# A change to a kernel

A Trainium2 kernel in raw Bass. Each change is traced through the code before it is run; then its result is given, and at the end why.

## The inputs

The reference program's inputs, by name, type and shape:

~~~text
x: float32 [16, 128, 256]
ctx_2048: float32 [16, 128, 256]
mask_BxSxS2_ff0: float32 [16, 128, 128]
g_xattn: float32 [4]
g_ffn: float32 [4]
L0_xattn_Wq: float32 [512, 256]
L0_xattn_Wk: float32 [256, 64]
L0_xattn_Wv: float32 [256, 64]
L0_xattn_Wsk: float32 [256, 64]
L0_xattn_Wsv: float32 [256, 64]
L0_xattn_Wo: float32 [256, 256]
L0_ffn_router_w: float32 [8, 256]
L0_ffn_w1: float32 [8, 256, 128]
L0_ffn_w2: float32 [8, 256, 128]
L0_ffn_w3: float32 [8, 128, 256]
L1_xattn_gamma: float32 []
L1_ffn_gate_w: float32 [8, 256]
L1_ffn_expert_w: float32 [8, 256, 256]
L1_ffn_expert_b: float32 [8, 256]
L2_xattn_wq: float32 [256, 256]
L2_xattn_bq: float32 [256]
L2_xattn_wk: float32 [256, 256]
L2_xattn_bk: float32 [256]
L2_xattn_wv: float32 [256, 256]
L2_xattn_bv: float32 [256]
L2_xattn_wo: float32 [256, 256]
L2_xattn_bo: float32 [256]
L2_ffn_factors: float32 [8, 256, 256]
L2_ffn_bias: float32 [256]
L3_ffn_w12: float32 [8, 256, 256]
L3_ffn_w3: float32 [8, 256, 128]
L3_ffn_router_w: float32 [8, 256]
L3_ffn_expert_bias: float32 [8]
L3_ffn_sw1: float32 [1024, 256]
L3_ffn_sw2: float32 [1024, 256]
L3_ffn_sw3: float32 [256, 1024]
~~~

## The kernel

This version passes the check below. Parts that the changes do not touch are left out, as marked.

~~~python
import numpy as np
from contextlib import ExitStack
import concourse.bass as bass
from concourse import mybir
F32 = mybir.dt.float32
BF16 = mybir.dt.bfloat16
F32R = mybir.dt.float32r
U32 = mybir.dt.uint32
ALU = mybir.AluOpType
ACT = mybir.ActivationFunctionType
AX = mybir.AxisListType
NB = 16
T = 128
C = 256
# ... lines 15 to 35 left out
    def __init__(self, sem, per, credit=0, base=0):
        self.sem, self.per, self.credit = sem, per, base + credit
        self.given = credit
    def at(self, item, k):
        return item * self.per + (k + self.credit)
def bass_program(nc, a, out, n_stages=8):
    ctx = ExitStack()
    with ctx:
        def sb(name, shape, dt=F32):
            return ctx.enter_context(nc.sbuf_tensor(name, shape, dt))
        def sem(name):
            return ctx.enter_context(nc.semaphore(name))
# ... lines 48 to 50 left out
        def bank(n, k=1):
            return psum[:, 512 * n:512 * (n + k)]
        x = sb("x", [128, NB, C])
        ident = sb("ident", [128, 128])
        identb = sb("identb", [128, 128], BF16)
        gates = sb("gates", [128, 9])
        loaded_x = [sem("loaded_x0"), sem("loaded_x1")]
        loaded_later = sem("loaded_later")
        loaded_c = sem("loaded_c")
        gates_ready = sem("gates_ready")
        x_done = Flag(sem("x_done"), 1)
        stats = sb("stats", [128, 4, 6])
        mv = sb("mv", [128, 4, 2])
        veps = sb("veps", [128, 4, 1])
        rstd = sb("rstd", [128, 4, 1])
        minus_half = sb("minus_half", [128, 1])
        xn = sb("xn", [128, 2, 2, C])
# ... lines 68 to 76 left out
        ext0 = sb("ext0", [128, 6144], BF16)
# ... lines 78 to 83 left out
        PT = sb("PT", [128, 12 * 512])
# ... lines 85 to 96 left out
        rden = sb("rden", [128, 512])
        bc_sb = sb("bc_sb", [128, 512])
# ... lines 99 to 124 left out
        dl = sb("dl", [128, 2, 1])
        th = sb("th", [128, 2, 8])
        wk = sb("wk", [128, 2, 2])
        den = sb("den", [128, 2, 1])
        oh = sb("oh", [128, 2, 2, TOP_E])
# ... lines 130 to 136 stand in the diff
        v_raw = sb("v_raw", [128, 2, 2 * 128])
# ... lines 138 to 145 stand in the diff
        gg = sb("gg", [128, 1])
        cnat = sb("cnat", [128, 2, C])
# ... lines 148 to 164 left out
        q_tmp = sb("q_tmp", [128, C])
# ... lines 166 to 181 left out
        def over(at, name, shape, dt=F32):
# ... lines 183 to 194 left out
        hTf = over(rden_at, "hTf", [128, 4, 2 * T])
        parts_at = here()
# ... lines 197 to 203 stand in the diff
        eb_split = Flag(sem("eb_split"), 5, 1)
        factors = PT[:, 2048:6144]
        fsum_ready = sem("fsum_ready")
        escr = nc.dram_tensor("escr", (3, TOP_E * C), BF16, kind="Internal").ap()
        kscr = nc.dram_tensor("kscr", (NB, 3, 128, C), BF16, kind="Internal").ap()
        qscr = nc.dram_tensor("qscr", (2, 3, 128, C), BF16, kind="Internal").ap()
# ... lines 210 to 215 left out
        def stage_flags(s, names, n_items=NB):
            for n, per, credit in names:
                count = NB // 2 if n[-1] in "01" else NB if (n, per, credit) in LN else n_items
                if (n, credit) not in shared:
                    shared[n, credit] = [sem(n + (f"_{credit}" if credit else "")), 0]
                entry = shared[n, credit]
                f[s, n] = Flag(entry[0], per, credit, entry[1])
                entry[1] += per * count
        given = set()
        def give(eng, keys):
            for key in keys:
                fl = f.get(key)
                if fl and fl.given and (key[1], fl.given) not in given:
                    given.add((key[1], fl.given))
                    eng.sem_inc(fl.sem, fl.given)
        LN = [("stats", 1, 0), ("mv", 1, 0), ("veps", 1, 0), ("rstd", 1, 0), ("xn", 1, 0)]
# ... lines 232 to 238 left out
        def ff_flags(s):
# ... lines 240 to 250 left out
            if s in (1, 7):
# ... lines 252 to 261 stand in the diff
                             ("mxT_psum", 1, 0), ("mxT", 1, 0), ("st", 1, 0), ("p", 2, 2), ("pv", 1, 0), ("pvc", 1, 0), ("pvT", 1, 0), ("rden", 1, 0), ("on", 1, 0),
                             ("oquant", 6, 0), ("oT_psum", 1, 0), ("oT", 1, 0), ("y", 1, 0), ("fin", 2, 0)])
        ff_flags(5)
        stage_flags(6, LN + [("w7_raw0", 16, 0), ("w7_raw1", 16, 0), ("w7_high", 1, 0), ("w7_low", 1, 0), ("ctx_loaded0", 16, 0), ("ctx_loaded1", 16, 0), ("rows_loaded0", 16, 0), ("rows_loaded1", 16, 0), ("s_psum", 1, 0), ("s", 1, 0), ("y", 1, 0)])
        ff_flags(7)
        ends[0] = (x_done.sem, NB)
# ... lines 268 to 270 left out
        for n, s in enumerate((2, 4, 6)):
            ends[s] = (x_done.sem, NB * (n + 2))
        block = ctx.enter_context(nc.Block())
        def plain(eng):
            eng.sem_inc(waited, 1)
# ... lines 276 to 286 left out
        def ln_stats(s, dve, b, slot, i4):
            F = lambda n: f[s, n]
            nc.vector.bn_stats(stats[:, i4], x[:, b]).then_inc(F("stats").sem, 1)
            dve.wait_ge(F("stats").sem, F("stats").at(b, 1))
            plain(dve)
            nc.vector.bn_aggr(mv[:, i4], stats[:, i4]).then_inc(F("mv").sem, 1)
        def ln_apply(s, dve, b, i4, out_):
            F = lambda n: f[s, n]
            dve.wait_ge(F("rstd").sem, F("rstd").at(b, 1))
            nc.vector.tensor_scalar(out_, x[:, b], mv[:, i4, 0:1], rstd[:, i4], ALU.subtract, ALU.mult).then_inc(F("xn").sem, 1)
        def rstd_step(st, pool):
            F = lambda n: f[st, n]
            def rs(b, s):
                pool.wait_ge(F("mv").sem, F("mv").at(b, 1))
                plain(pool)
                nc.gpsimd.tensor_scalar(veps[:, s], mv[:, s, 1:2], EPS_LN, None, ALU.add).then_inc(F("veps").sem, 1)
                pool.wait_ge(F("veps").sem, F("veps").at(b, 1))
                nc.gpsimd.tensor_tensor(rstd[:, s], veps[:, s], minus_half[:], ALU.pow).then_inc(F("rstd").sem, 1)
            return rs
        def pool_stage(st, pool):
            rs = rstd_step(st, pool)
# ... lines 308 to 311 left out
        def split3(V, eng, src, dst, res, fl, item, k0=0):
# ... lines 313 to 323 left out
        def pipeline(eng, first, body, last, ahead=1, n_items=NB):
            first()
            body(None, 0, ahead, 0, ahead // 2, 0)
            loops = (n_items - 1 - ahead) // 2
# ... lines 328 to 344 left out
        def s0_dve(dve):
            F = lambda n: f[0, n]
            V = nc.vector
            def wait(n, b, k):
                dve.wait_ge(F(n).sem, F(n).at(b, k))
# ... lines 350 to 365 left out
            def normalise(p):
                wait("pvT", p, 1)
                pv = bank(2).rearrange("p (m w) -> p m w", w=32)
                V.reciprocal(rden[:, 0:32].rearrange("p (m u) -> p m u", u=2), pv[:, :, 16:18]).then_inc(F("rden").sem, 1)
                wait("rden", p, 1)
                V.tensor_tensor(o_n[:].rearrange("p q h -> p (q h)").rearrange("p (m u d) -> p m u d", u=2, d=D0),
                                pv[:, :, 0:16].rearrange("p m (u d) -> p m u d", u=2),
                                rden[:, 0:32].rearrange("p (m u) -> p m u", u=2).unsqueeze(3).to_broadcast([128, 16, 2, D0]), ALU.mult).then_inc(F("on").sem, 1)
# ... lines 374 to 376 left out
            def maxima(b, k):
                fill = SCORE_FILLS[k]
                w, m, u0 = QUERY_WINDOWS[fill[0][0]][1], len(fill), 4 * fill[0][0] + fill[0][1]
                wait("sq", b, k + 1)
                src = bank(4, 2).rearrange("p (e c) -> p e c", e=2)[:, :, 0:m * w].rearrange("p e (j w) -> p e j w", w=w)
                V.tensor_reduce(mx0[:, u0:u0 + m].rearrange("p j e -> p e j"), src, axis=AX.X, op=ALU.max, negate=True).then_inc(F("mx").sem, 1)
# ... lines 383 to 386 left out
            def body(i, s, half_i):
                pp, b, n, m = i - 2, i, i + 1, i + 2
# ... lines 389 to 416 left out
                    V.tensor_copy(mxq0[:].rearrange("p b q -> p (b q)"), bank(4).bitcast(BF16)[:, 0:512]).then_inc(F("mxT").sem, 1)
# ... lines 418 to 421 left out
            def wait(n, b, k):
                act.wait_ge(F(n).sem, F(n).at(b, k))
# ... lines 424 to 462 left out
            def wait(n, b, k):
                pe.wait_ge(F(n).sem, F(n).at(b, k))
# ... lines 465 to 510 left out
                t.then_inc(F("sq").sem, 1)
# ... lines 512 to 528 left out
                t.then_inc(F("st").sem, 1)
# ... lines 530 to 596 left out
                    values(p, 1 - s, VALUE_TILES[2:6]).then_inc(F("pv").sem, 1)
# ... lines 598 to 604 left out
                    t.then_inc(F("mxT_psum").sem, 1)
# ... lines 606 to 612 left out
            def wait(n, b, k):
                pool.wait_ge(F(n).sem, F(n).at(b, k))
                plain(pool)
# ... lines 616 to 645 left out
            def body(i, s, half_i):
                b, n, m = i, i + 1, i + 2
                if among(m):
                    rs(m, s)
                if among(n):
                    k_split(n, 1 - s)
                if among(b):
                    place_values(b, s)
                    context(b, s, half_i)
# ... lines 655 to 659 left out
        def quant(dve, src, dst, sc, tmp, fl, item, k0, amax_done=False):
# ... lines 661 to 719 left out
                nc.vector.bn_aggr(mv[:, 2 * s + u], stats[:, 2 * s + u]).then_inc(F("mv").sem, 1)
# ... lines 721 to 725 left out
            pe.wait_ge(F("xn").sem, F("xn").at(2 * p + 1, 1))
# ... lines 727 to 852 left out
            def first():
                ff_front_pe(st, pe, 0, 0)
                router_pe(st, pe, 0, 0)
# ... lines 856 to 885 left out
            def first():
                if st == 1:
                    act.wait_ge(w_loaded[1], 16)
                    split_weights(0)
                    split_weights(1)
                ff_front_act(st, act, 0, 0)
                router_act(st, act, 0)
# ... lines 893 to 909 left out
        def glu_dve(st, dve):
# ... lines 911 to 925 left out
            def add(b, s, i):
                acc = F("acc")
                dve.wait_ge(F("y").sem, F("y").at(b, i + 1))
                if i > 0:
                    dve.wait_ge(acc.sem, acc.at(b, i))
                for u in range(2):
                    t = V.scalar_tensor_tensor(x[:, 2 * b + u], bank(4 + i % 2)[:, C * u:C * (u + 1)], cw[:, s, u, i:i + 1], x[:, 2 * b + u], ALU.mult, ALU.add)
                t.then_inc(acc.sem, 1)
            def first():
                ff_front_dve(st, dve, 0, 0)
                if st == 1:
                    split_weights(0)
                low_x(st, dve, 0, 0)
                if st == 1:
                    split_weights(1)
                for k in range(ROUTE_STEPS[st]):
                    router_step(st, dve, 0, 0, k)
# ... lines 943 to 984 left out
        def s3_pe(pe):
            F = lambda n: f[3, n]
            MM = nc.tensor.matmul
            def first():
                ff_front_pe(3, pe, 0, 0)
                router_pe(3, pe, 0, 0)
# ... lines 991 to 1012 left out
        def s3_act(act):
# ... lines 1014 to 1016 left out
            def first():
                for j in range(4):
                    if j == 1:
                        front(0, 0)
                    nc.scalar.copy(w3h[:, :, 512 * j:512 * (j + 1)], w3e[:, :, 512 * j:512 * (j + 1)]).then_inc(w3_high, 1)
            pipeline(act, first, lambda p, b, n, s, turn, turn_b: front(n, 1 - s) if n is not None else None, lambda p, s: None, n_items=NB // 2)
        def s3_dve(dve):
# ... lines 1024 to 1028 left out
            def first():
                ff_front_dve(3, dve, 0, 0)
                split_weights(0)
                low_x(3, dve, 0, 0)
                for k in range(ROUTE_STEPS[3]):
                    router_step(3, dve, 0, 0, k)
                for j in range(1, 4):
                    split_weights(j)
            def body(p, b, n, s, turn, turn_b):
# ... lines 1038 to 1041 left out
                for j in range(4):
                    dve.wait_ge(F("y").sem, F("y").at(b, j + 1))
                    for e in range(2):
                        for u in range(2):
# ... lines 1046 to 1048 left out
                            nc.vector.scalar_tensor_tensor(x[:, 2 * b + u], bank(2 + 2 * (j % 2) + u)[:, C * e:C * (e + 1)], cw[:, s, u, 2 * j + e:2 * j + e + 1],
                                                           x[:, 2 * b + u], ALU.mult, ALU.add).then_inc(acc.sem, 1)
# ... lines 1051 to 1061 left out
            def body(p, b, n, s, turn, turn_b):
                pe.wait_ge(F("xnT").sem, F("xnT").at(b, 1))
                if n is not None:
                    ff_front_pe(5, pe, n, 1 - s)
                pe.wait_ge(F("acc").sem, F("acc").at(b, -1))
                for u in range(2):
                    for c in range(NC):
                        t = nc.tensor.matmul(bank(2 + s)[:, C * u:C * (u + 1)], xnT[:, s, c, T * u:T * (u + 1)], fsum[:, c], start=(c == 0), stop=(c == NC - 1))
                t.then_inc(F("y").sem, 1)
# ... lines 1071 to 1075 left out
        def s5_dve(dve):
            F = lambda n: f[5, n]
            V = nc.vector
            def first():
                ff_front_dve(5, dve, 0, 0)
                ff_front_dve(5, dve, 1, 1)
            def body(p, b, n, s, turn, turn_b):
                xs = x[:, bass.ds(2 * b, 2)]
                V.tensor_tensor(xs, xs, fb[:].unsqueeze(1).to_broadcast([128, 2, C]), ALU.add).then_inc(F("bias").sem, 1)
# ... lines 1085 to 1087 left out
                dve.wait_ge(F("bias").sem, F("bias").at(b, 1))
                dve.wait_ge(F("y").sem, F("y").at(b, 1))
# ... lines 1090 to 1137 stand in the diff
            P.memset(tail[:, 0:816], 0.0).then_inc(v2_ready, 1)
# ... lines 1139 to 1264 stand in the diff
                sp.dma_start(ctxT[:, s], a["ctxT"][:, b]).then_inc(F(f"ctx_loaded{s}").sem, 16)
                sp.dma_start(msk[:, s, 0], a["mask"][:, b]).then_inc(F(f"msk_loaded{s}").sem, 16)
# ... lines 1267 to 1269 left out
            with sp.Fori(0, NB // 2 - 1) as i:
# ... lines 1271 to 1275 left out
        def s4_pool(pool):
            F = lambda n: f[4, n]
            P = nc.gpsimd
            rs = rstd_step(4, pool)
            def split(b, s, turn, wait=True):
                pool.wait_ge(F(f"msk_loaded{s}").sem, F(f"msk_loaded{s}").at(turn, 32))
                plain(pool)
                if wait:
                    pool.wait_ge(F("st").sem, F("st").at(b, -1))
                    plain(pool)
                P.tensor_copy(mskp[:, s, :, 0], msk[:, s]).then_inc(F("msk").sem, 1)
                pool.wait_ge(F("msk").sem, F("msk").at(b, 1))
                P.tensor_tensor(mskp[:, s, :, 1], msk[:, s], mskp[:, s, :, 0].bitcast(F32), ALU.subtract).then_inc(F("msk").sem, 1)
# ... lines 1289 to 1296 left out
        def s4_dve(dve):
            F = lambda n: f[4, n]
            V = nc.vector
            def wait(n, b, k):
                dve.wait_ge(F(n).sem, F(n).at(b, k))
            def quantise(b, s):
                wait("xn", b, 1)
                quant(dve, xn[:, s, 0], qx[:], qsc[:, s], qt_f[:], F("quant"), b, 0)
            def scale(b, s):
# ... lines 1306 to 1315 left out
            def finish(p):
                wait("pvT", p, 1)
                pv = bank(3).rearrange("p (h w) -> p h w", w=32)
                V.reciprocal(rden[:, 0:16].unsqueeze(2), pv[:, :, 16:17]).then_inc(F("rden").sem, 1)
# ... lines 1320 to 1322 left out
                                rden[:, 0:16].rearrange("p (r g) -> p r g", r=4).unsqueeze(3).to_broadcast([128, 4, 4, 16]), ALU.mult).then_inc(F("on").sem, 1)
# ... lines 1324 to 1335 left out
            def first():
                ln_stats(4, dve, 0, None, 0)
                ln_apply(4, dve, 0, 0, xn[:, 0, 0])
                quantise(0, 0)
                scale(0, 0)
# ... lines 1341 to 1345 left out
                    V.tensor_reduce(mx4[:, 8 * k:8 * k + 8], bank(4 + 2 * k, 2).rearrange("p (h l) -> p h l", h=8), axis=AX.X, op=ALU.max, negate=True).then_inc(F("mx").sem, 1)
# ... lines 1347 to 1351 left out
                V.tensor_copy(mxq4[0:48, :], bank(2).bitcast(BF16)[0:48, 0:128]).then_inc(F("mxT").sem, 1)
# ... lines 1353 to 1364 left out
        def s4_act(act):
            F = lambda n: f[4, n]
            A = nc.scalar
            def wait(n, b, k):
                act.wait_ge(F(n).sem, F(n).at(b, k))
# ... lines 1370 to 1382 left out
            def first():
                copy_x(0)
                copy_k(0, 0)
                copy_q(0, 0)
# ... lines 1387 to 1404 left out
        def s4_pe(pe):
            F = lambda n: f[4, n]
            MM = nc.tensor.matmul
            def wait(n, b, k):
                pe.wait_ge(F(n).sem, F(n).at(b, k))
# ... lines 1410 to 1445 left out
                t.then_inc(F("pv").sem, 1)
# ... lines 1447 to 1462 left out
            def first():
                transpose_x(0)
                project(0, 0, 0)
                transpose_q(0)
# ... lines 1467 to 1476 left out
                t.then_inc(F("sq").sem, 1)
# ... lines 1478 to 1484 left out
                nc.tensor.transpose(bank(2).bitcast(BF16)[0:48, 0:128], mxp4[:].rearrange("p r h -> p (r h)"), identb[:]).then_inc(F("mxT_psum").sem, 1)
# ... lines 1486 to 1494 left out
                t.then_inc(F("st").sem, 1)
# ... lines 1496 to 1533 left out
        def s6_dve(dve):
# ... lines 1535 to 1538 left out
            def first():
                norm(0, 0)
                norm(1, 1)
            def body(p, b, n, s, turn, turn_b):
                if n is not None:
                    dve.wait_ge(F("s_psum").sem, F("s_psum").at(b, 1))
                    norm(n, s)
                dve.wait_ge(F("w7_high").sem, F("w7_high").at(b, 1))
                nc.vector.tensor_tensor(w7l[:, bass.ds(b * W7C, W7C)], w7_raw[:, s], w7h[:, bass.ds(b * W7C, W7C)].bitcast(F32), ALU.subtract).then_inc(F("w7_low").sem, 1)
                dve.wait_ge(F("y").sem, F("y").at(b, 1))
                nc.vector.scalar_tensor_tensor(x[:, b], bank(4 + s)[:, 0:C], gates[:, 3:4], x[:, b], ALU.mult, ALU.add).then_inc(x_done.sem, 1)
# ... lines 1550 to 1559 left out
        def s6_pe(pe):
            F = lambda n: f[6, n]
            MM = nc.tensor.matmul
            def scores(b, s, turn):
                pe.wait_ge(F("xn").sem, F("xn").at(b, 1))
                pe.wait_ge(F(f"rows_loaded{s}").sem, F(f"rows_loaded{s}").at(turn, 16))
                for n in range(2):
                    t = MM(bank(2 + s)[:, C * n:C * (n + 1)], xn[:, s, 0, 128 * n:128 * (n + 1)], cnat[:, s], start=True, stop=True)
                t.then_inc(F("s_psum").sem, 1)
            def body(p, b, n, s, turn, turn_b):
                if n is not None:
                    scores(n, 1 - s, turn)
                pe.wait_ge(F(f"ctx_loaded{s}").sem, F(f"ctx_loaded{s}").at(turn_b, 16))
                pe.wait_ge(F("s").sem, F("s").at(b, 1))
                pe.wait_ge(x_done.sem, b + (3 * NB - 1))
# ... lines 1575 to 1581 left out
        def ctx_split(pool, fetch):
            def one(b, u, turn):
                first = isinstance(b, int) and b < 2
                last = isinstance(b, int) and b >= NB - 2
                pool.wait_ge(c_in[u], turn * 16 + 16)
                plain(pool)
                if not first:
                    pool.wait_ge(c_out[u], turn * 16)
                split3(nc.gpsimd, pool, cnat[:, u], lambda n: cparts[:, u, n], cres[:], c_parts, b)
                pool.wait_ge(c_parts.sem, c_parts.at(b, 4))
                pool.dma_start(kscr[b].rearrange("r p n -> p r n"), cparts[:, u]).then_inc(c_out[u], 16)
# ... lines 1593 to 1596 left out
        def _(sp):
# ... lines 1598 to 1602 left out
            sp.dma_start(ext0[:, 0:2400], a["ext0"].bitcast(BF16)).then_inc(loaded_s0, 16)
            sp.dma_start(w0o, a["w0o"]).then_inc(loaded_s0, 16)
            sp.dma_start(x[:, 2:NB], a["x"][:, 2:NB]).then_inc(loaded_x[1], 16)
            sp.dma_start(arena[:, 0:10240], a["w13"]).then_inc(w_loaded[1], 16)
# ... lines 1607 to 1613 stand in the diff
                sp.dma_start(wq_n, a["w4n"].rearrange("p (w o c) -> p w o c", w=2, o=2)).then_inc(w_loaded[4], 16)
            if n_stages > 2:
# ... lines 1616 to 1619 left out
            if n_stages > 3:
# ... lines 1621 to 1629 left out
            for q in range(4):
                if n_stages == 8:
                    sp.wait_ge(f[7, "acc"].sem, f[7, "acc"].at(2 * q + 2, 0))
                else:
                    sp.wait_ge(*ends[n_stages - 1])
# ... lines 1635 to 1637 left out
        def _(act):
# ... lines 1639 to 1645 left out
            A.activation(gates[:, 0:8], gates[:, 0:8], ACT.Tanh).then_inc(gates_ready, 1)
            for s in range(2):
                A.copy(q_parts[:, s, :, 48:64], q_const[:].rearrange("p (h r) -> p h r", h=H0))
                A.copy(k_parts[:, s, :, :, 48:64], k_const[:].rearrange("p (c h r) -> p c h r", c=2, h=HK0)).then_inc(gates_ready, 1)
            give(act, [(2, "p")])
            s0_act(act)
            for s, prog in enumerate((None, lambda: glu_act(1, act), lambda: s2_act(act), lambda: s3_act(act), lambda: s4_act(act),
                                      lambda: s5_act(act), lambda: s6_act(act), lambda: glu_act(7, act))):
                if 0 < s < n_stages:
                    stage_over(act, s)
                    if s == 1:
                        act.wait_ge(loaded_later, LOADS_1)
                    prog()
        @block.vector
        def _(dve):
            V = nc.vector
            V.memset(minus_half[:], -0.5)
            V.memset(v0[:, 0], 0.0)
# ... lines 1664 to 1670 stand in the diff
            dve.wait_ge(zero_ready, 2)
# ... lines 1672 to 1674 left out
            give(dve, [(s, n) for s in (1, 3, 5, 7) for n in ("h", "acc", "lg")])
# ... lines 1676 to 1683 left out
            V.tensor_tensor(gg[:], gates[:, 1:2], gates[:, 8:9], ALU.mult).then_inc(G.sem, 1)
            dve.wait_ge(G.sem, 1)
            s0_dve(dve)
            if n_stages > 1:
                stage_over(dve, 1)
                dve.wait_ge(loaded_later, LOADS_1)
# ... lines 1690 to 1705 left out
            if n_stages > 5:
                stage_over(dve, 5)
                V.tensor_scalar(fb[:], fb[:], gates[:, 6:7], None, ALU.mult).then_inc(G.sem, 1)
# ... lines 1709 to 1717 left out
        def _(pool):
            P = nc.gpsimd
# ... lines 1720 to 1737 left out
            for s in range(1, n_stages):
# ... lines 1739 to 1741 left out
                elif s == 4:
# ... lines 1743 to 1745 left out
                    P.tensor_copy(fsum, fv[:, 0]).then_inc(fsum_ready, 1)
                    for k in range(1, 8):
                        pool.wait_ge(fsum_ready, k)
                        P.tensor_tensor(fsum, fsum, fv[:, k], ALU.add).then_inc(fsum_ready, 1)
# ... lines 1750 to 1756 left out
        def _(pe):
# ... lines 1758 to 1761 left out
            for s, prog in enumerate((None, lambda: glu_pe(1, pe), lambda: (s4_weights_pe(pe) if n_stages > 4 else None, s2_pe(pe)), lambda: s3_pe(pe), lambda: s4_pe(pe),
                                      lambda: s5_pe(pe), lambda: s6_pe(pe), lambda: glu_pe(7, pe))):
                if 0 < s < n_stages:
                    stage_over(pe, s)
                    if s in (1, 3):
                        pe.wait_ge(w_loaded[1], 16)
                        pe.wait_ge(loaded_later, LOADS_1)
# ... lines 1769 to 1774 left out
                    if s == 7:
# ... lines 1776 to 1782 stand in the diff
        return ((u + 0x7FFF + ((u >> 16) & 1)) >> 16).astype(np.uint16)
    def back(bits):
        return (bits.astype(np.uint32) << 16).view(np.float32)
    def chunks(w):
        return np.ascontiguousarray(w.reshape(NC, 128, -1).transpose(1, 0, 2))
    d = {}
    d["x"] = np.ascontiguousarray(inp["x"].transpose(1, 0, 2))
    d["ctxT"] = np.ascontiguousarray(inp["ctx_2048"].reshape(NB, T, NC, 128).transpose(3, 0, 2, 1))
# ... lines 1791 to 1834 left out
    s1, s2 = (inp[n].reshape(8, 128, C).transpose(0, 2, 1) for n in ("L3_ffn_sw1", "L3_ffn_sw2"))
    down = np.concatenate([inp["L3_ffn_w3"].transpose(0, 2, 1), inp["L3_ffn_sw3"].T.reshape(8, 128, C)])
    d["w7"] = np.ascontiguousarray(np.concatenate(units(np.concatenate([w12[:, :, :128], s1]), np.concatenate([w12[:, :, 128:], s2]), down), 1))
    d["wr"] = np.ascontiguousarray(np.stack([chunks(inp[n].T) for n in ("L0_ffn_router_w", "L1_ffn_gate_w", "L3_ffn_router_w")], 1))
    d["iota8"] = np.ascontiguousarray(np.broadcast_to(np.arange(8, dtype=np.float32), (128, 8)))
    d["sbias"] = np.ascontiguousarray(np.broadcast_to(inp["L3_ffn_expert_bias"], (128, 8)))
# ... lines 1841 to 1849 stand in the diff
    d["bkc"] = np.ascontiguousarray(inp["L2_xattn_bk"].reshape(2, 2, 4, 16).transpose(0, 2, 1, 3).reshape(2, 128).T)
    d["wvT"] = chunks(inp["L2_xattn_wv"].T)
    d["rows4"] = np.ascontiguousarray(np.broadcast_to(np.stack([inp["L2_xattn_bq"], inp["L2_xattn_bv"], inp["L2_xattn_bo"]]), (128, 3, C)))
    d["w4n"] = np.ascontiguousarray(np.stack([inp[n].reshape(2, 128, C).transpose(1, 0, 2) for n in ("L2_xattn_wq", "L2_xattn_wo")], 1).reshape(128, -1))
    d["mask"] = np.ascontiguousarray(inp["mask_BxSxS2_ff0"].transpose(1, 0, 2))
    d["maskT"] = np.ascontiguousarray(inp["mask_BxSxS2_ff0"].transpose(2, 0, 1))
    sel = np.zeros((96, 16, 128), np.float32)
# ... lines 1857 to 1876 left out
~~~

## The check

Each version is built for the chip and then run in the instruction-level simulator with its race detector on. The run must end, and the outputs must be finite and agree with the reference within bounds. A version can fail by a data race, a semaphore race, a deadlock, NaN or inf, wrong values, a read of memory that it has not written, or a refusal by the build. The simulator fills memory that was never written with NaN and refuses most reads of bytes that still belong to an earlier tile.

## Change 1, to the kernel above

~~~diff
--- before.py
+++ after.py
@@ -130,7 +130,7 @@
         ohs = sb("ohs", [128, 2, 2, TOP_E])
         cw = sb("cw", [128, 2, 2, TOP_E])
         sil = sb("sil", [128, 2, 2 * T])
-        qop = ext0[0:96, 0:4096].rearrange("p (s h n) -> p s h n", s=2, h=8)
+        qop = ext0[0:120, 0:6144].rearrange("p (s h n) -> p s h n", s=3, h=8)
         xparts_at = here()
         xparts = sb("xparts", [128, 2, 3, C], BF16)
         xres = sb("xres", [128, C])
@@ -138,8 +138,6 @@
         v2 = tail[:, 0:768].rearrange("p (s l m w) -> p s l m w", s=2, l=2, m=4)
         ones2 = tail[:, 768:816]
         v2_ready = sem("v2_ready")
-        sel2 = sb("sel2", [96, 8, 128], BF16)
-        mxq2 = sb("mxq2", [96, C], BF16)
         mx2 = sb("mx2", [128, 2, 8])
         mxr2 = sb("mxr2", [128, 2, 8])
         mxp2 = sb("mxp2", [128, 2, 3, 8], BF16)
@@ -197,7 +195,8 @@
         W7C = W7 // NB
         w7_raw = over(parts_at, "w7_raw", [128, 2, W7C])
         with nc.sbuf_tensor("q_parts", [128, 2, H0, R0], BF16) as q_parts:
-            kop = q_parts[:].rearrange("p s h r -> p (s h r)")[0:96].rearrange("p (s h n) -> p s h n", s=2, h=8)
+            kop01 = q_parts[:].rearrange("p s h r -> p (s h r)")[0:120].rearrange("p (s h n) -> p s h n", s=2, h=8)
+        kop = [kop01[:, 0], kop01[:, 1], PT[0:120, 4096:5120].bitcast(BF16).rearrange("p (h n) -> p h n", h=8)]
         mskp = sb("mskp", [128, 2, 2, 2, T], F32R)
         ident_r = sb("ident_r", [128, 128], F32R)
         eb_in, eb_out, eb_loaded = sem("eb_in"), sem("eb_out"), sem("eb_loaded")
@@ -252,10 +251,11 @@
                 names += [("up", n, 0), ("silu", n, 0), ("h", n, 2)]
             stage_flags(s, names, NB // 2)
         ff_flags(1)
-        stage_flags(2, LN + [("parts", 5, 0), ("q_stored0", 16, 0), ("q_stored1", 16, 0), ("q_loaded0", 96, 0), ("q_loaded1", 96, 0),
-                             ("k_loaded0", 96, 0), ("k_loaded1", 96, 0), ("v_loaded0", 16, 0), ("v_loaded1", 16, 0), ("v", 1, 0),
-                             ("sq", 4, 0), ("mx", 4, 0), ("mparts", 4, 0), ("mxT_psum", 1, 0), ("mxT", 1, 0), ("st", 4, 0), ("p", 4, 2),
+        stage_flags(2, LN + [("parts", 4, 0), ("q_stored0", 16, 0), ("q_stored1", 16, 0), ("v_loaded0", 16, 0), ("v_loaded1", 16, 0), ("v", 1, 0),
+                             ("sq", 4, 0), ("mx", 4, 0), ("mparts", 4, 0), ("mxT_psum", 1, 0), ("mxT", 2, 0), ("st", 4, 0), ("p", 4, 0),
                              ("pv", 1, 0), ("rden", 1, 0), ("on", 1, 0)])
+        sel2_in = sem("sel2_in")
+        k_in2, q_in2 = ([sem(f"{n}_in2_{u}") for u in range(3)] for n in "kq")
         ff_flags(3)
         stage_flags(4, LN + [("ctx_loaded0", 16, 0), ("ctx_loaded1", 16, 0), ("msk_loaded0", 32, 0), ("msk_loaded1", 32, 0), ("msk", 2, 0), ("quant", 6, 0), ("xT_psum", 1, 0), ("xT", 1, 0), ("q_psum", 1, 0), ("k_psum", 1, 0),
                              ("qdve", 3, 0), ("k", 2, 0), ("qT_psum", 1, 0), ("qT", 1, 0), ("sq", 1, 0), ("mx", 2, 0), ("mparts", 4, 0),
@@ -1090,48 +1090,67 @@
                 V.scalar_tensor_tensor(xs, bank(2 + s).rearrange("p (u c) -> p u c", u=2), gs5[:], xs, ALU.mult, ALU.add).then_inc(F("acc").sem, 1)
             pipeline(dve, first, body, lambda p, s: None, ahead=2, n_items=NB // 2)
         POS_Q, POS_K = (0, 1, 0, 1, 0, 2), (0, 0, 1, 1, 2, 0)
+        def s2_turns(body):
+            for i in range(-3, NB + 2):
+                body(i, i % 2)
+        def inside(b):
+            return 0 <= b < NB
         def s2_sp(sp):
             F = lambda n: f[2, n]
-            def load_k(b, s):
+            def wait(n, b, k):
+                sp.wait_ge(F(n).sem, F(n).at(b, k))
+            def load_k(n):
                 for r in range(6):
-                    sp.dma_start(kop[16 * r:16 * (r + 1), s], kscr[b, POS_K[r]].rearrange("(h d) n -> d h n", d=16)).then_inc(F(f"k_loaded{s}").sem, 16)
-            def load_v(b, s):
-                sp.dma_start(v_raw[:, s], a["ctxT16"][:, b]).then_inc(F(f"v_loaded{s}").sem, 16)
-            def store_q(b, s, turn):
-                sp.wait_ge(F("parts").sem, F("parts").at(b, 5))
-                sp.dma_start(qscr[s].rearrange("r p n -> p r n"), xparts[:, s]).then_inc(F(f"q_stored{s}").sem, 16)
-            def load_q(b, s, turn):
-                sp.wait_ge(F(f"q_stored{s}").sem, F(f"q_stored{s}").at(turn, 16))
-                for r in range(6):
-                    sp.dma_start(qop[16 * r:16 * (r + 1), s], qscr[s, POS_Q[r]].rearrange("(h d) n -> d h n", d=16)).then_inc(F(f"q_loaded{s}").sem, 16)
+                    sp.dma_start(kop[n % 3][16 * r:16 * (r + 1)], kscr[n, POS_K[r]].rearrange("(h d) n -> d h n", d=16)).then_inc(k_in2[n % 3], 16)
+            def load_v(n):
+                sp.dma_start(v_raw[:, n % 2], a["ctxT16"][:, n]).then_inc(F(f"v_loaded{n % 2}").sem, 16)
+            for k in range(3):
+                sp.dma_start(kop[k][96:120].rearrange("p h n -> p (h n)"), a["sel2"].bitcast(BF16)).then_inc(sel2_in, 16)
             for u in range(2):
                 sp.wait_ge(c_out[u], 16 * (NB // 2))
-            for b in range(2):
-                load_k(b, b)
-                load_v(b, b)
+            for n in range(2):
+                load_k(n)
+                load_v(n)
             stage_over(sp, 2)
-            for b in range(2):
-                store_q(b, b, 0)
-                load_q(b, b, 0)
-            with sp.Fori(0, NB // 2 - 1) as i:
-                for u in range(2):
-                    b, n = i * 2 + u, i * 2 + (u + 2)
-                    store_q(n, u, i + 1)
-                    sp.wait_ge(F("st").sem, F("st").at(b, 4))
-                    load_k(n, u)
-                    load_q(n, u, i + 1)
-                    sp.wait_ge(F("v").sem, F("v").at(b, 1))
-                    load_v(n, u)
+            load_k(2)
+            def body(i, s):
+                n, sn = i + 3, 1 - s
+                if not inside(n):
+                    return
+                wait("parts", n, 4)
+                sp.dma_start(qscr[sn].rearrange("r p n -> p r n"), xparts[:, sn]).then_inc(F(f"q_stored{sn}").sem, 16)
+                if i >= 0:
+                    wait("st", i, 4)
+                    load_k(n)
+                wait(f"q_stored{sn}", n // 2, 16)
+                for r in range(6):
+                    sp.dma_start(qop[16 * r:16 * (r + 1), n % 3], qscr[sn, POS_Q[r]].rearrange("(h d) n -> d h n", d=16)).then_inc(q_in2[n % 3], 16)
+                if n >= 2:
+                    wait("v", n - 2, 1)
+                    load_v(n)
+            s2_turns(body)
         def s2_pool(pool):
             F = lambda n: f[2, n]
             P = nc.gpsimd
             rs = rstd_step(2, pool)
-            def lay(b, s, turn, wait=True):
-                pool.wait_ge(F(f"v_loaded{s}").sem, F(f"v_loaded{s}").at(turn, 16))
+            def wait(n, b, k):
+                pool.wait_ge(F(n).sem, F(n).at(b, k))
                 plain(pool)
-                if wait:
-                    pool.wait_ge(F("pv").sem, F("pv").at(b, -1))
-                    plain(pool)
+            def normalise(n, s):
+                wait("rstd", n, 1)
+                P.tensor_scalar(xn[:, s, 0], x[:, n], mv[:, s, 0:1], rstd[:, s], ALU.subtract, ALU.mult).then_inc(F("xn").sem, 1)
+            def operands(n, s):
+                wait("xn", n, 1)
+                if n >= 2:
+                    wait(f"q_stored{s}", n // 2 - 1, 16)
+                split3(P, pool, xn[:, s, 0], lambda r: xparts[:, s, r], xres[:], F("parts"), n)
+            def add(p):
+                wait("on", p, 1)
+                P.tensor_tensor(x[:, p], x[:, p], q_tmp[:], ALU.add).then_inc(x_done.sem, 1)
+            def lay(b, s):
+                wait(f"v_loaded{s}", b // 2, 16)
+                if b >= 2:
+                    wait("pv", b - 2, 1)
                 raw = v_raw[:, s].rearrange("p (l m e d) -> p l m e d", l=2, e=2, d=16)
                 P.tensor_copy(v2[:, s, :, :, 0:16], raw[:, :, :, 0])
                 P.tensor_copy(v2[:, s, :, :, 32:48], raw[:, :, :, 1]).then_inc(F("v").sem, 1)
@@ -1139,126 +1158,145 @@
             pool.wait_ge(v2_ready, 1)
             P.memset(ones2[:, 0:16], 1.0)
             P.memset(ones2[:, 32:48], 1.0).then_inc(v2_ready, 1)
-            rs(0, 0)
-            rs(1, 1)
-            lay(0, 0, 0, False)
-            rs(2, 0)
-            lay(1, 1, 0, False)
-            loops = (NB - 4) // 2
-            with pool.Fori(0, loops) as i:
-                for u in range(2):
-                    rs(i * 2 + (u + 3), (u + 1) % 2)
-                    lay(i * 2 + (u + 2), u, i + 1)
-            b = NB - 3
-            rs(b + 2, (b + 2) % 2)
-            lay(b + 1, (b + 1) % 2, (b + 1) // 2)
-            lay(b + 2, (b + 2) % 2, (b + 2) // 2)
+            def body(i, s):
+                pp, b, n = i - 2, i, i + 3
+                if inside(n):
+                    rs(n, 1 - s)
+                    normalise(n, 1 - s)
+                if inside(pp):
+                    add(pp)
+                if inside(n):
+                    operands(n, 1 - s)
+                if inside(b):
+                    lay(b, s)
+            s2_turns(body)
         def s2_dve(dve):
             F = lambda n: f[2, n]
             V = nc.vector
             def wait(n, b, k):
                 dve.wait_ge(F(n).sem, F(n).at(b, k))
-            def operands(b, s):
-                ln_apply(2, dve, b, s, xn[:, s, 0])
-                P = F("parts")
-                wait("xn", b, 1)
-                split3(V, dve, xn[:, s, 0], lambda n: xparts[:, s, n], xres[:], P, b)
-                V.tensor_copy(dl[:, 0, 0:1], dl[:, 0, 0:1]).then_inc(P.sem, 1)
-            def finish(p):
+            def reciprocals(p, s):
                 wait("pv", p, 1)
-                V.reciprocal(bc_sb[:, 0:C], bank(3)[:, C:2 * C]).then_inc(F("rden").sem, 1)
+                if p > 0:
+                    wait("on", p - 1, 1)
+                V.reciprocal(bc_sb[:, 0:C], bank(2 + s)[:, C:2 * C]).then_inc(F("rden").sem, 1)
+            def scale(p, s):
                 wait("rden", p, 1)
-                V.scalar_tensor_tensor(q_tmp[:], bank(3)[:, 0:C], gg[:], bc_sb[:, 0:C], ALU.mult, ALU.mult).then_inc(F("on").sem, 1)
-                wait("on", p, 1)
-                V.tensor_tensor(x[:, p], x[:, p], q_tmp[:], ALU.add).then_inc(x_done.sem, 1)
-            def first():
-                for b in range(2):
-                    ln_stats(2, dve, b, None, b)
-                for b in range(2):
-                    operands(b, b)
-                if n_stages > 4:
+                if p > 0:
+                    dve.wait_ge(x_done.sem, NB + p)
+                V.scalar_tensor_tensor(q_tmp[:], bank(2 + s)[:, 0:C], gg[:], bc_sb[:, 0:C], ALU.mult, ALU.mult).then_inc(F("on").sem, 1)
+            def maxima(b, k):
+                wait("sq", b, k + 1)
+                V.tensor_reduce(mx2[:, k // 2, 4 * (k % 2):4 * (k % 2) + 4], bank(4 - 4 * (k % 2), 2).rearrange("p (h l) -> p h l", h=4),
+                                axis=AX.X, op=ALU.max, negate=True).then_inc(F("mx").sem, 1)
+            def body(i, s):
+                pp, b, n = i - 2, i, i + 3
+                if inside(b):
+                    maxima(b, 0)
+                    maxima(b, 1)
+                if inside(n):
+                    if n >= 2:
+                        wait("xn", n - 2, 1)
+                    ln_stats(2, dve, n, None, 1 - s)
+                if inside(pp):
+                    reciprocals(pp, s)
+                if inside(b):
+                    maxima(b, 2)
+                if inside(pp):
+                    scale(pp, s)
+                if i == -1 and n_stages > 4:
                     s4_weights_dve(dve)
-            def body(p, b, n, s, turn, turn_b):
-                if n is not None:
-                    ln_stats(2, dve, n, None, s)
-                for k in range(4):
-                    wait("sq", b, k + 1)
-                    V.tensor_reduce(mx2[:, k // 2, 4 * (k % 2):4 * (k % 2) + 4], bank(4 + 2 * (k % 2), 2).rearrange("p (h l) -> p h l", h=4),
-                                    axis=AX.X, op=ALU.max, negate=True).then_inc(F("mx").sem, 1)
-                wait("mx", b, 4)
-                split3(V, dve, mx2[:], lambda n: mxp2[:, :, n], mxr2[:], F("mparts"), b)
-                wait("mxT_psum", b, 1)
-                V.tensor_copy(mxq2[0:24, :], bank(1).bitcast(BF16)[0:24, 0:256]).then_inc(F("mxT").sem, 1)
-                if p is not None:
-                    finish(p)
-                if n is not None:
-                    operands(n, s)
-            pipeline(dve, first, body, lambda p, s: finish(p), ahead=2)
+                if inside(b):
+                    maxima(b, 3)
+                    wait("mx", b, 4)
+                    split3(V, dve, mx2[:], lambda n: mxp2[:, :, n], mxr2[:], F("mparts"), b)
+            s2_turns(body)
         def s2_act(act):
             F = lambda n: f[2, n]
-            def body(p, b, n, s, turn, turn_b):
-                for k in range(4):
-                    act.wait_ge(F("st").sem, F("st").at(b, k + 1))
-                    nc.scalar.activation(PT[:, 1024 * k:1024 * (k + 1)], bank(4 + 2 * (k % 2), 2), ACT.Exp, scale=0.25).then_inc(F("p").sem, 1)
-            pipeline(act, lambda: None, body, lambda p, s: None, ahead=2)
+            def body(i, s):
+                p, b = i - 1, i
+                if inside(p):
+                    for k in range(4):
+                        act.wait_ge(F("st").sem, F("st").at(p, k + 1))
+                        nc.scalar.activation(PT[:, 1024 * k:1024 * (k + 1)], bank(6, 2), ACT.Exp, scale=0.25).then_inc(F("p").sem, 1)
+                if inside(b):
+                    act.wait_ge(F("mxT_psum").sem, F("mxT_psum").at(b, 1))
+                    src = bank(2 + s).bitcast(BF16)[0:24, 0:256].unsqueeze(1).to_broadcast([24, 4, C])
+                    for e in range(2):
+                        nc.scalar.copy(qop[96:120, b % 3].rearrange("p (m e) n -> p m e n", e=2)[:, :, e], src).then_inc(F("mxT").sem, 1)
+            s2_turns(body)
         def s2_pe(pe):
             F = lambda n: f[2, n]
             MM = nc.tensor.matmul
             def wait(n, b, k):
                 pe.wait_ge(F(n).sem, F(n).at(b, k))
-            def values(b, s, parts):
-                ptv = PT[:, 0:4096].rearrange("p (m e l q) -> p m e l q", m=4, e=2, l=2)
-                wait("v", b, 1)
-                wait("p", b, 4)
-                if parts[0] == 0:
-                    pe.wait_ge(x_done.sem, b + NB)
+            def scores(b, k):
+                if k < 2:
+                    if b > 0:
+                        wait("mx", b - 1, k + 3)
+                else:
+                    wait("mx", b, k - 1)
+                if k == 0:
+                    pe.wait_ge(q_in2[b % 3], b // 3 * 96 + 96)
+                    pe.wait_ge(k_in2[b % 3], b // 3 * 96 + 96)
+                qt, h0 = k // 2, 4 * (k % 2)
+                for h in range(4):
+                    t = MM(bank(4 - 4 * (k % 2), 2)[:, 256 * h:256 * (h + 1)], qop[0:96, b % 3, h0 + h, 128 * qt:128 * (qt + 1)], kop[b % 3][0:96, h0 + h], start=True, stop=True)
+                t.then_inc(F("sq").sem, 1)
+            def key_scores(p, k):
+                wait("mxT", p, 1 + k // 2)
+                if p > 0 or k > 0:
+                    wait("p", p, k)
+                e, lt = k // 2, k % 2
+                for m in range(4):
+                    h = 2 * m + e
+                    t = MM(bank(6, 2)[:, 256 * m:256 * (m + 1)], kop[p % 3][:, h, 128 * lt:128 * (lt + 1)], qop[:, p % 3, h], start=True, stop=True)
+                t.then_inc(F("st").sem, 1)
+            def values(p, s, k):
+                e, lt = k // 2, k % 2
+                if k == 0:
+                    wait("v", p, 1)
+                    wait("mxT", p, 2)
+                    if p >= 2:
+                        wait("on", p - 2, 1)
+                wait("p", p, k + 1)
+                for what in range(2):
+                    for m in range(4):
+                        g = (v2[:, s, lt, m] if what == 0 else ones2)[:, 16 * e:16 * e + 32]
+                        t = MM(bank(2 + s)[32 * m:32 * (m + 1), C * what:C * (what + 1)], g, PT[:, 1024 * k + 256 * m:1024 * k + 256 * (m + 1)],
+                               start=(k == 0 and what == 0), stop=(k == 3), skip_group_check=True)
+                return t
+            pe.wait_ge(v2_ready, 2)
+            pe.wait_ge(sel2_in, 48)
+            def body(i, s):
+                p, b, n = i - 1, i, i + 1
+                if inside(p):
+                    key_scores(p, 0)
+                if inside(b):
+                    scores(b, 2)
+                if inside(p):
+                    key_scores(p, 1)
+                    values(p, 1 - s, 0)
+                if inside(b):
+                    scores(b, 3)
+                if inside(p):
+                    key_scores(p, 2)
+                    values(p, 1 - s, 1)
+                    key_scores(p, 3)
+                    values(p, 1 - s, 2)
+                if inside(n):
+                    scores(n, 0)
+                if inside(b):
+                    wait("mparts", b, 4)
                     plain(pe)
-                for k in parts:
-                    e, lt = k // 2, k % 2
-                    for what in range(2):
-                        for m in range(4):
-                            g = (v2[:, s, lt, m] if what == 0 else ones2)[:, 16 * e:16 * e + 32]
-                            t = MM(bank(3)[32 * m:32 * (m + 1), C * what:C * (what + 1)], g, ptv[:, m, e, lt],
-                                   start=(k == 0 and what == 0), stop=(k == 3), skip_group_check=True)
-                if parts[-1] == 3:
-                    t.then_inc(F("pv").sem, 1)
-            def body(p, b, n, s, turn, turn_b):
-                wait(f"q_loaded{s}", turn_b, 96)
-                wait(f"k_loaded{s}", turn_b, 96)
-                for k in range(4):
-                    if k < 2:
-                        wait("p", b, k - 1)
-                    else:
-                        wait("mx", b, k - 1)
-                    qt, h0 = k // 2, 4 * (k % 2)
-                    for h in range(4):
-                        t = MM(bank(4 + 2 * (k % 2), 2)[:, 256 * h:256 * (h + 1)], qop[:, s, h0 + h, 128 * qt:128 * (qt + 1)], kop[:, s, h0 + h], start=True, stop=True)
-                    t.then_inc(F("sq").sem, 1)
-                    if p is not None and k == 1:
-                        values(p, 1 - s, range(0, 2))
-                if p is not None:
-                    values(p, 1 - s, range(2, 3))
-                wait("mparts", b, 4)
-                plain(pe)
-                for qt in range(2):
-                    t = nc.tensor.transpose(bank(1).bitcast(BF16)[0:24, 128 * qt:128 * (qt + 1)], mxp2[:, qt].rearrange("p r h -> p (r h)"), identb[:])
-                t.then_inc(F("mxT_psum").sem, 1)
-                if p is not None:
-                    values(p, 1 - s, range(3, 4))
-                wait("mxT", b, 1)
-                for k in range(4):
-                    if k < 2:
-                        wait("mx", b, 3 + k)
-                    else:
-                        wait("p", b, k - 1)
-                    for j in range(2):
-                        h = 2 * k + j
-                        for lt in range(2):
-                            o = bank(4 + 2 * (k % 2) + j)[:, 256 * lt:256 * (lt + 1)]
-                            MM(o, sel2[:, h], mxq2[:], start=True, stop=False)
-                            t = MM(o, kop[:, s, h, 128 * lt:128 * (lt + 1)], qop[:, s, h], start=False, stop=True)
-                    t.then_inc(F("st").sem, 1)
-            pipeline(pe, lambda: pe.wait_ge(v2_ready, 2), body, lambda p, s: values(p, s, range(4)), ahead=2)
+                    for qt in range(2):
+                        t = nc.tensor.transpose(bank(2 + s).bitcast(BF16)[0:24, 128 * qt:128 * (qt + 1)], mxp2[:, qt].rearrange("p r h -> p (r h)"), identb[:])
+                    t.then_inc(F("mxT_psum").sem, 1)
+                if inside(p):
+                    values(p, 1 - s, 3).then_inc(F("pv").sem, 1)
+                if inside(n):
+                    scores(n, 1)
+            s2_turns(body)
         def s4_sp(sp):
             F = lambda n: f[4, n]
             def load(b, s):
@@ -1607,7 +1645,6 @@
             for t, name in ((wr, "wr"), (iota8, "iota8"), (sbias, "sbias"), (bkc, "bkc"), (fb, "fb")):
                 sp.dma_start(t[:], a[name]).then_inc(loaded_later, 16)
             sp.dma_start(rows4[:, 0:3], a["rows4"]).then_inc(loaded_later, 16)
-            sp.dma_start(sel2[:], a["sel2"].bitcast(BF16)).then_inc(loaded_later, 16)
             s0_sp(sp)
             if n_stages > 1:
                 stage_over(sp, 1)
@@ -1664,7 +1701,6 @@
             V.memset(qpad[:], 0.0)
             V.memset(onesf[:], 1.0)
             V.memset(ones96[:], 1.0)
-            V.memset(mxq2[:], 0.0)
             V.memset(mxq4[:], 0.0)
             V.memset(dl[:], 0.0)
             V.memset(th[:], 0.0).then_inc(zero_ready, 1)
@@ -1776,7 +1812,7 @@
                         pe.wait_ge(f[6, "w7_low"].sem, NB)
                     prog()
 LOADS_0 = 16 * (2 + 2 + 4)
-LOADS_1 = 16 * 7
+LOADS_1 = 16 * 6
 def layouts(inp):
     def bf16(v):
         u = np.ascontiguousarray(v, np.float32).view(np.uint32).astype(np.uint64)
@@ -1841,9 +1877,7 @@
     d["eb"] = np.ascontiguousarray(inp["L1_ffn_expert_b"].reshape(128, 16))
     d["ctx"] = np.ascontiguousarray(inp["ctx_2048"].transpose(1, 0, 2))
     d["ctxT16"] = np.ascontiguousarray(inp["ctx_2048"].reshape(NB, 8, 16, 2, 128).transpose(4, 0, 3, 1, 2).reshape(128, NB, 256))
-    sel = np.zeros((96, 8, 128), np.float32)
-    for h in range(8):
-        sel[h:24:8, h] = 1.0
+    sel = np.broadcast_to(np.tile(np.eye(8, dtype=np.float32), (3, 1))[:, :, None], (24, 8, C)).reshape(24, -1)
     d["sel2"] = bf16(sel)
     wk = inp["L2_xattn_wk"].T.reshape(C, 2, 2, 4, 16).transpose(0, 1, 3, 2, 4)
     d["wkT"] = np.ascontiguousarray(chunks(wk.reshape(C, -1)).reshape(128, NC, 2, 128))
~~~

### Trace

1. The hunks in order.
 - `qop` grows to 120 partitions and three slots of `ext0`. `sel2` and `mxq2` go.
 - `kop` becomes three slots: two in `q_parts`, the third in `PT[0:120, 4096:5120]`.
 - Stage 2 flags: "parts" 5 to 4, "mxT" 1 to 2, "p" from `("p", 4, 2)` to `("p", 4, 0)`. The load flags are replaced by `sel2_in`, `k_in2` and `q_in2`.
 - `s2_sp`, `s2_pool`, `s2_dve`, `s2_act` and `s2_pe` are rewritten over `range(-3, NB + 2)`.
 - The `sel2` load and `mxq2` memset go, `LOADS_1` becomes 96, and `d["sel2"]` becomes 24 by 2048.

2. Shapes. 6144 / (3·8) = 256 columns per head in `qop`. `PT[0:120, 4096:5120]` is 1024 fp32 columns, so 2048 bf16, 8·256. `sel2` is (24, 8·256), matching `kop[k][96:120]` flattened. Row 96+8r+h' holds 1 for head h'=h only; `qop` row 96+8r+h' holds part r of head h'. The 120-row contraction therefore adds the three parts of one head's negated maximum. One load left `loaded_later`, and 7 becomes 6. Shapes and values close.

3. Act's copy reads PSUM partitions 0:24 and writes SBUF partitions 96:120; Act may do both. `src` is [24, 4, 256], and so is the output for each e. The new Pool operands are `x`, `mv`, `rstd`, `xn`, `xparts`, `q_tmp`: all SBUF, so the ban on GpSimd in PSUM (the Trainium skill, PSUM) is kept.

4. PSUM banks. `scores` uses 4,5 for even k and 0,1 for odd k. `scores(n,0)` waits mx ≥ 4(n−1)+3, the maximum read of the previous k=2. k=1 waits 4(n−1)+4; k=2 and 3 wait mx(b,1) and mx(b,2). Each covers the last reader of its pair. `key_scores` uses 6,7 behind "p", 4p+k, so the preceding Exp has read. These close.

5. Bank 2+s holds first the transpose of b, then the values of b. `values` waits `mxT(p,2)`, so Act has read the transpose. Could the transpose of b meet DVE's `scale(b-2)`? It waits mparts(b,4), and DVE issues that split after `scale(pp)` in the same body, on a strict FIFO. It closes.

6. Trips of the ring. i=−3: SP stores q of item 0 and loads `qop` slot 0. i=−1: PE runs `scores(0,0)` and `scores(0,1)`. i=0: DVE takes mx of 0, ln_stats(3), the split; PE transposes; Act raises mxT to 2. i=1: PE runs `key_scores(0,·)`, Act raises "p" 1 to 4, PE ends pv(0). i=2: DVE scales item 0 and Pool adds it. SP at i=−1 waits v(0), which Pool gives at i=0 after mv(3), needing sq(0,2); item 0's operands were loaded already. At i=0 SP waits st(0,4), which needs q and k of items 0 to 2 only. No cycle here.

7. Middle and last trips. At n=9, `load_k(9)` waits st(6,4), after which slot 0 of both `kop` and `qop` is free. `q_in2[0]` then rises to 4·96, and `scores(9,0)` waits 9//3·96+96=384. At i=17 only item 15 remains: DVE scales it, waiting x_done NB+15, which Pool gave with item 14. Stage 2 ends at x_done 2·NB, as `ends[2]` asks.

8. Is `qscr[sn]` free when item n is stored? Loads of item 0 are issued at i=−3. The store of item 2 at i=−1 waits only `parts(2)`, which goes back to mv(2), xn(0) and `q_stored0`; none waits for `q_in2[0]`. That leaves a DRAM write after read with no wait on `q_in2[0]` between its two transfers, both on the SP queue. The Trainium skill's DMA page says nothing orders DMAs across the sixteen engines, though within one engine's queue a later completion implies that earlier reads finished. This is a possible race; whether the detector treats one queue as ordered is not shown.

9. Third slots. `sel2` goes into `kop[2]` before `stage_over(sp, 2)`, while `load_k(2)` stands after it. Stage 1's use of `PT`, the definition of `tail` and other views of `ext0` are left out, so no finding rests on them.

10. The "p" flag: who gives the credit? `stage_flags` keys semaphores by `(n, credit)`. Before, stage 2 `("p", 4, 2)` and stage 4 `("p", 2, 2)` shared `("p", 2)`, with credit 2 given once. The giver is Act: `give(act, [(2, "p")])`. `give` does nothing unless `fl.given` is nonzero. Now f[2,"p"].given is 0, so that call increments nothing.

11. Is stage 4 still expecting the credit? Its printed line is unchanged, `("p", 2, 2)`, and `at` is `item * self.per + (k + self.credit)`. With base B, the wait for both Exp parts of item 15 is 30+2+2+B = 34+B. Act's increments in stage 4 total 2·16 = 32, so the semaphore ends at 32+B. B counts only increments of earlier users, without credits. The total stays 2 short.

12. Could another line give it? The printed DVE give names only "h", "acc" and "lg". A `(4, "p")` give may lie in omitted lines, but before this change it would have been redundant, since `given` drops the second. The stage 4 PE waits are left out too; the matmul that consumes the probabilities has to wait on this flag, and at least the last item's full wait cannot be met. With lookahead shorter than one item the stop comes at item 0.

13. Stage 2's own use of "p" with credit 0 is sound: `key_scores` skips the wait at p=0, k=0, and `values` waits 4p+k+1. The defect appears only in stage 4, which the change did not edit.

14. Ranking. Stage 2 meets the possible `qscr` overlap first, but both its transfers sit on one queue. The missing credit of two follows from printed lines, on every schedule, unless an unseen give exists. The forecast is a hang in stage 4: PE waits for a "p" value that Act never reaches, and the later stages and the output wait behind it.

Verdict before the run: it deadlocks (chance of passing: 16 in 100).

### Result

The version deadlocked.

~~~text
DeadlockException: Deadlock detected!
simulate(): machine quiescent with 39 timeline(s) still parked — deadlock:
  core 0 I-11949: parked on SemWait { wait: SyncWait { sync_type: semaphore, id: 199, ant_name: Some("p_2"), wait_mode: sem_ge_imm, wait_value: Some(1), wait_reg: None }, receive_overhead_ns: 29 }
  core 0 I-1296: parked on SemWait { wait: SyncWait { sync_type: semaphore, id: 151, ant_name: Some("st"), wait_mode: sem_ge_imm, wait_value: Some(129), wait_reg: None }, receive_overhead_ns: 8 }
[cut]
~~~

## Trying a fix

Steps 10 to 12 found this. I-11949 waits `p_2` ≥ 1: with base 0, `at(0, -1)` is -1+2, the unpaid credit. I-1296, likely stage 4's Act, waits `st` ≥ 129. The retained Act `give` must name `(4, "p")`, whose flag still carries the credit.

~~~diff
--- before.py
+++ after.py
@@ -1685,5 +1685,5 @@
                 A.copy(q_parts[:, s, :, 48:64], q_const[:].rearrange("p (h r) -> p h r", h=H0))
                 A.copy(k_parts[:, s, :, :, 48:64], k_const[:].rearrange("p (c h r) -> p c h r", c=2, h=HK0)).then_inc(gates_ready, 1)
-            give(act, [(2, "p")])
+            give(act, [(4, "p")])
             s0_act(act)
             for s, prog in enumerate((None, lambda: glu_act(1, act), lambda: s2_act(act), lambda: s3_act(act), lambda: s4_act(act),
~~~

Act now raises `p_2` by 2 before stage 0, so the parked wait for 1 passes and the last full wait becomes 34 against 32 plus 2. Stage 2 uses the separate credit-free flag. No space or load count changes. The run had reached stage 4, which weighs against an early fault; the remaining risk is a wrong value in the new stage 2, or a race in what had not yet run. Chance of passing: 84 in 100.

The patched version passed the check.

The run confirms that the missing credit was the fault and that `(4, "p")` supplies it. It does not settle `qscr` reuse outside the check, since the patched version was not run on a chip. The patch cures the fault and gives up no overlap and no part of the change. Writing stage 2's flag back to credit 2 would pay the semaphore too, since the give in stage 2's name would act again on the key that stage 4 shares, but it would take back that entry of the change. That I-1296 is stage 4's Act rests on left-out lines: a wait `at(0, 1)` on `st` has the same value as Pool's printed wait `at(b, -1)` in `split` for item 2, so the value alone does not tell the two apart.

## Why change 1 failed

Flags share a semaphore by the key `(n, credit)`, and `give` acts only `if fl and fl.given`. A give therefore pays a semaphore only if the stage it names still carries the credit. In the passing kernel stages 2 and 4 shared that key, so the give in stage 2's name covered stage 4 as well. The rule comes from the code. A chip would hang as well (not run): the wait cannot be met.

The trace in hindsight. The forecast before the first run was right, and steps 10 and 11 decided it. Step 6 is false in "needs q and k of items 0 to 2 only": `key_scores(0, 3)` is issued before `scores(2, 0)`, so only items 0 and 1 are needed; the step's conclusion stands. Step 1 is false in "The load flags are replaced": only `q_loaded` and `k_loaded` are, while `v_loaded0` and `v_loaded1` stay; nothing later rests on it. Step 3's list of Pool operands omits `xres`, which is in SBUF too, so its conclusion stands. Step 12 rested on left-out waits and a guess about lookahead; the message puts the stop at a credit wait of item 0, and shows that no other give reached `p_2`. Step 8's reuse of `qscr` stands unaltered in the patched version, and the check did not flag it. Within one ring the later write follows the earlier read; across engines SP's wait for the full `q_stored` of the other slot, whose store it issued after those reads on the same queue and over all sixteen engines, orders it too, though no chip was run. The passing run settles step 9 for the check only.

To carry over. When a change alters a flag's initial credit where stages share semaphores by name and credit, list every remaining user of that key and check that the give names a stage whose flag still carries the credit.
